# A change to a kernel

A Trainium2 kernel in raw Bass. Each change is traced through the code before it is run; then its result is given, and at the end why.

## The inputs

From the reference program:

~~~python
kernel_name = 'mk_lm_tower_d1_tok_ids256_r4_664faf'
~~~

The reference program's inputs, by name, type and shape:

~~~text
x: int32 [2, 2048]
L0_tok_emb_2: float32 [125000, 64]
L0_tok_emb_3: float32 [125000, 64]
L0_tok_emb_4: float32 [125000, 64]
L0_attn_Wk1: float32 [64, 64]
L0_attn_bk1: float32 [64]
L0_attn_Wk2: float32 [64, 64]
L0_attn_bk2: float32 [64]
L0_attn_Wq1: float32 [64, 64]
L0_attn_bq1: float32 [64]
L0_attn_Wq2: float32 [64, 64]
L0_attn_bq2: float32 [64]
L0_attn_Wv: float32 [64, 64]
L0_attn_bv: float32 [64]
L0_attn_ln_w: float32 [64]
L0_attn_ln_b: float32 [64]
L0_attn_Wo: float32 [64, 64]
L0_attn_bo: float32 [64]
L0_ffn_w1s: float32 [255, 64]
L0_ffn_b1s: float32 [255]
L0_ffn_w2s: float32 [255, 64, 64]
L0_ffn_b2s: float32 [255, 64]
~~~

## The kernel

This version passes the check below. Parts that the changes do not touch are left out, as marked.

~~~python
from contextlib import ExitStack
import concourse.bass as bass
from concourse import mybir
F32 = mybir.dt.float32
BF16 = mybir.dt.bfloat16
I32 = mybir.dt.int32
ALU = mybir.AluOpType
ACT = mybir.ActivationFunctionType
AXX = mybir.AxisListType.X
P = 128
B, T, D = 2, 2048, 64
K = 64
VOCAB = 125000
PRIME = 31
EPS = 1e-5
NT = B * T // P
TB = T // P
GT = 4
HP = GT // 2
NG = NT // GT
GN = GT * P
HN = HP * P
PAR = 64
NW = 9
GW = 32
TOKEN = 2 * D
PW = 2 * D + 2
CH = 4
NB = 3
S = P // 2
ND = PAR // 2
UNIT = 8
FU = PAR // UNIT
SU = 3
NU = FU + SU + 1
OVP = 72
OVD = OVP // 2
SLOTS = PAR * NT * P
OV0 = PAR * S
CLEAR = 3
FAR = 1 << 16
TWO_PI = 6.283185
ROUND = 12582912.0
GUESS = 1585597824.0
W01, W23, W45, W7, W6 = 0, 2, 10, 42, 106
NBLK = 170
CLS = 5 * D + GW
COLUMNS = [("ID", P), ("MASK", P), ("IOTA", P), ("FREQ", 1), ("OFF", 1), ("ANGLE", 1), ("ROUND", 1), ("EPS", NG // B * 3 * GT), ("W1", P), ("W2", P),
           ("WV", D), ("WO", D), ("HH", P), ("TREE", P), ("CLASS", P), ("B1", 1), ("B2K", 1), ("B2Q", 1), ("BNODE", 1),
           ("LNW", 1), ("LNB", 1), ("BV", D), ("BO", D), ("MEANROW", P), ("TURN", 1), ("KEEP", 1), ("LEAST", 1), ("LATER1", 1), ("LATER2", 1),
           ("SEL", 5 * P), ("TOKEN", NT), ("RANK", OVP)]
C = {}
C_ALL = 0
for _name, _n in COLUMNS:
    C[_name] = C_ALL
    C_ALL += _n
def summed(g):
    return GT - (g * GT + GT) // TB + g * GT // TB
class Chain:
    def __init__(self, eng, sem):
        self.eng, self.sem, self.n = eng, sem, 0
    def put(self, ins):
        self.n += 1
        ins.then_inc(self.sem, 1)
    def settle(self):
        self.eng.wait_ge(self.sem, self.n)
def build(nc, x, emb2, emb3, emb4, small, nodes, paths, turns, out):
    with ExitStack() as ctx:
        def sb(name, shape, dt=F32):
            return ctx.enter_context(nc.sbuf_tensor(name, shape, dt))
        def psum(name, shape):
            return ctx.enter_context(nc.psum_tensor(name, shape, F32))
        def sem(name):
            return ctx.enter_context(nc.semaphore(name))
        def sems(names):
            return [sem(n) for n in names.split()]
        xq0 = psum("xq0", [P, 512])
        hs0 = psum("hs0", [P, 512])
        mm = psum("mm", [P, 2, 512])
        sc = psum("sc", [P, GT, P])
        yp = psum("yp", [P, 2, 512])
        mr = psum("mr", [P, 512])
        cw = sb("cw", [P, C_ALL])
        def const(name, rows=P, n=None):
            return cw[0:rows, C[name]:C[name] + (n or dict(COLUMNS)[name])]
        ident, mask, iota = const("ID"), const("MASK"), const("IOTA")
        tri64 = sb("tri64", [P, P], BF16)
        ones64 = sb("ones64", [P, P], BF16)
        onesb = sb("onesb", [P, P], BF16)
        iotab = sb("iotab", [1, GT, PAR], BF16)
        sel = sb("sel", [P, 4, 5, P], BF16)
        claw = sb("claw", [P, P], BF16)
        w1d = sb("w1d", [P, P])
        lnwo = sb("lnwo", [D, D])
        lnb64 = sb("lnb64", [D, P])
        wpd = sb("wpd", [P, 2 * P])
        wqd = sb("wqd", [P, P])
        xi = sb("xi", [NT, 3 + P], I32)
        xf = sb("xf", [NT, 3 + P])
        hs = sb("hs", [P, 3, NT])
        hq = sb("hq", [P, 3, NT])
        idx = sb("idx", [P, 3, NT], I32)
        pages = sb("pages", [P, NT * 3 * D])
        emb = pages[:, 0:NT * 3 * D].rearrange("p (t j d) -> p t j d", t=NT, j=3)
        att = sb("att", [P, UNIT * 5 * D])
        tsum, xp = (att[:, n * 2 * GT * D:(n + 1) * 2 * GT * D].rearrange("p (b t d) -> p b t d", b=2, t=GT) for n in range(2))
        xT = att[:, 4 * GT * D:4 * GT * D + 2 * HN].rearrange("p (b s) -> p b s", b=2)
        yT, fT = (att[:, 4 * GT * D + n * HN:4 * GT * D + (n + 1) * HN] for n in (2, 3))
        xfin, rtmp = (att[:, 4 * GT * D + 4 * HN + n * GT * D:4 * GT * D + 4 * HN + (n + 1) * GT * D].rearrange("p (t d) -> p t d", t=GT)
                      for n in range(2))
        bn = sb("bn", [P, 3 * GT, 3])
        rv, ry, ra, rb = (sb(n, [P, 3 * GT]) for n in ("rv", "ry", "ra", "rb"))
        nbias = sb("nbias", [P, GT])
        scratch = sb("scratch", [P, 2 * 5 * GN])
        late = scratch[:, 3 * 2 * GN:]
        hid = late[:, 0:GN]
        xov = sb("xov", [P, OVD, PW])
        pay = xov[:, 0:NT, :]
        ph, pu, pr = (scratch[:, n * 2 * GN:(n + 1) * 2 * GN].rearrange("p (a s) -> p a s", a=2) for n in range(3))
        feat = sb("feat", [P, 2, 2, GN])
        kft, pt = (late[:, n * GN:(n + 1) * GN].rearrange("p (t f) -> p t f", t=GT) for n in (1, 2))
        st = late[:, 3 * GN:4 * GN].rearrange("p (t d) -> p t d", t=2 * GT)
        bits = sb("bits", [P, HN], BF16)
        h2 = pay[:, :, D:TOKEN]
        one = sb("one", [P, NT, PAR], BF16)
        lsum = sb("lsum", [P, PAR], BF16)
        lpart = sb("lpart", [P, PAR], BF16)
        row0 = sb("row0", [P, GT])
        idx1 = sb("idx1", [P, NT], I32)
        wf = sb("wf", [P, NBLK, D])
        path = sb("path", [D + 1, PAR, GW])
        xs = pages[:, 0:ND * PW].rearrange("p (a w) -> p a w", w=PW)
        spare = pages[:, ND * PW:]
        xo = spare[:, 0:4 * PW].rearrange("p (n w) -> p n w", n=4)
        yo = spare[:, 4 * PW:4 * PW + 4 * D].rearrange("p (n d) -> p n d", n=4)
        yTs = spare[:, 1024:1024 + 2 * P]
        vq = sb("vq", [P, OVD])
        wov = sb("wov", [P, SU, UNIT, CLS])
        wlast = att[:].rearrange("p (m d) -> p m d", m=UNIT)
        plast = sb("plast", [D + 1, 2, UNIT, GW])
        x1 = feat[:].rearrange("p a b s -> p (a b s)")[:, 0:NB * 4 * P].rearrange("p (b t s) -> p b t s", b=NB, t=4)
        xb = sb("xb", [P, NB, 4, P])
        la, ge, s6 = (sb(n, [P, P]) for n in ("la", "ge", "s6"))
        wvt, hcat = la[0:D, :], ge[0:D, :]
        g32, gr32 = (sb(n, [P, P]) for n in ("g32", "gr32"))
        g16, gr16 = (sb(n, [P, P], BF16) for n in ("g16", "gr16"))
        gT = sb("gT", [P, NB, P], BF16)
        zT = scratch[:].rearrange("p (b c s) -> p b c s", b=2, c=5)
        roi = sb("roi", [P, ND], I32)
        rot = sb("rot", [P, CH])
        iov = sb("iov", [P, OVD], I32)
        io4 = sb("io4", [P, 4], I32)
        onesf = sb("onesf", [P, PAR])
        cnt, oca, ocb, oce, occ, exc, cu, cv = (sb(n, [PAR, 1]) for n in ("cnt", "oca", "ocb", "oce", "occ", "exc", "cu", "cv"))
        ge1, page1 = (sb(n, [PAR, OVP]) for n in ("ge1", "page1"))
        ub, vb = (sb(n, [PAR, P]) for n in ("ub", "vb"))
        rowf = sb("rowf", [1, OVP])
        valid = sb("valid", [P, OVD])
        held = sb("held", [P, OVD], I32)
        pgi = sb("pgi", [1, OVP + 2], I32)
        pgs = sb("pgs", [1, OVP], I32)
        slots = nc.dram_tensor("slots", (SLOTS, PW), F32, kind="Internal").ap()
        s_ids, s_ident, s_small, s_wf, s_slot0, s_path = sems("s_ids s_ident s_small s_wf s_slot0 s_path")
        s_xs = [sem(f"s_xs{c}") for c in range(ND // CH)]
        g_clear, dv = sems("g_clear dv")
        d_ids, p_ids, d_idx, d_fold, p_fold, d_wvt, p_wp, d_ready = sems("d_ids p_ids d_idx d_fold p_fold d_wvt p_wp d_ready")
        g_emb = [sem(f"g_emb{g}") for g in range(NG)]
        g_scat = [sem(f"g_scat{g}") for g in range(NG)]
        d_ln1, d_phase, d_mask, d_state, d_keep, d_h2, d_xf = sems("d_ln1 d_phase d_mask d_state d_keep d_h2 d_xf")
        d_bits, d_one, d_rank, d_slot, d_count = sems("d_bits d_one d_rank d_slot d_count")
        p_xT, p_q, p_hid, p_sc, p_phk, p_phq, p_inc, p_y, p_wp2 = sems("p_xT p_q p_hid p_sc p_phk p_phq p_inc p_y p_wp2")
        p_kft, p_hT, p_node, p_mis, p_rank = sems("p_kft p_hT p_node p_mis p_rank")
        a_xp, a_xT, a_hid, a_tk, a_tq, a_turn, a_sin, a_kft, a_yT, a_fT, a_pay = sems(
            "a_xp a_xT a_hid a_tk a_tq a_turn a_sin a_kft a_yT a_fT a_pay")
        p_cnt, d_ovc, p_ovi, d_cmp, p_pg, d_pg, d_rows = sems("p_cnt d_ovc p_ovi d_cmp p_pg d_pg d_rows")
        s_turn, s_every, d_xo, d_iov = sems("s_turn s_every d_xo d_iov")
        s_more = [sem(f"s_more{n}") for n in range(SU)]
        s_wov = [sem(f"s_wov{n}") for n in range(SU)]
        s_plast, s_ploop, s_wlast, s_step = sems("s_plast s_ploop s_wlast s_step")
        p_x, a_xb, a_x, p_lg, a_lg, a_act, d_g, a_g16, d_gr, a_gr16, d_gT = sems("p_x a_xb a_x p_lg a_lg a_act d_g a_g16 d_gr a_gr16 d_gT")
        p_g, d_z, p_mm, a_y, p_y2, d_y = sems("p_g d_z p_mm a_y p_y2 d_y")
        d_yo, g_out, g_ov, g_turn, g_step = sems("d_yo g_out g_ov g_turn g_step")
        def bc_mid(ap, shape):
            return ap.unsqueeze(1).to_broadcast(shape)
        def tile(t):
            return slice(t * P, (t + 1) * P)
        def columns(n, count=1):
            return slice(n * S, (n + count) * S)
        def double_rows(u, n):
            return xs[:, 4 * u + n, :] if u < FU else xov[:, 4 * (u - FU) + n, :] if u < NU - 1 else xo[:, n, :]
        def page_path(u, m, looped):
            return path[:, UNIT * u + m, :] if u < FU else wov[0:D + 1, u - FU, m, 5 * D:] if u < NU - 1 else plast[:, looped, m, :]
        def page_weights(u, m, c):
            return (wov[:, u - FU] if u < NU - 1 else wlast)[:, m, c * D:(c + 1) * D]
        def tiles(g):
            return slice(g * GT, (g + 1) * GT)
        def half(h):
            return slice(h * D, (h + 1) * D)
        ids = x.rearrange("b t -> (b t)")
        xps, qps = xq0[:, 0:HN], xq0[:, HN:2 * HN]
        hps, nodeps = hs0[:, 0:HN], hs0[:, HN:2 * HN]
        yps, incps = yp[:, 0, 0:HN], yp[:, 0, HN:2 * HN].rearrange("p (t d) -> p t d", t=GT)
        wps = yp[:, 1].rearrange("p (t w) -> p t w", t=GT)
        misps, rankps = mr[:, 0:GT * PAR], mr[:, GT * PAR:2 * GT * PAR]
        tp, lgps = xq0, hs0
        tp1, lgps1 = sc[:].rearrange("p a b -> p (a b)"), mr
        gps = [mm[:].rearrange("p a b -> p (a b)"), yp[:].rearrange("p a b -> p (a b)")]
        zps = sc[:].rearrange("p a b -> p (a b)")[:, 0:2 * P]
        backps = mr[:, 0:4 * D].rearrange("p (j h d) -> p j h d", j=2, h=2)
        ovps = sc[:].rearrange("p a b -> p (a b)")
        rows_out = out.rearrange("b t d -> (b t) d")
        block = ctx.enter_context(nc.Block())
        @block.sync
        def _(sp):
            rows = ids.rearrange("(n p) -> n p", p=P)
            sp.dma_start(xi[0:NT, 3:3 + P], rows).then_inc(s_ids, 16)
            sp.dma_start(cw[:, P:C_ALL], small[:, P:C_ALL]).then_inc(s_small, 16)
            flat = slots[0:CLEAR * OV0].rearrange("(q a) d -> q (a d)", q=P)
            quarter = (NBLK + 3) // 4
            width, zero = CLEAR * OV0 // P * PW, wf[:].rearrange("p b d -> p (b d)")[:, NBLK * D - OV0 // P * PW // 2:]
            sp.wait_ge(g_clear, 1)
            for n in range(2 * CLEAR):
                w = width // (2 * CLEAR)
                sp.wait_ge(g_emb[n // 2], 16 * 3 * GT)
                sp.dma_start(flat[:, n * w:(n + 1) * w], zero[:, 0:w]).then_inc(s_slot0, 16)
            for n in range(4):
                b0, b1 = n * quarter, min(NBLK, (n + 1) * quarter)
                sp.wait_ge(g_emb[n + CLEAR], 16 * 3 * GT)
                if n == 2:
                    sp.wait_ge(s_slot0, 32 * CLEAR)
                sp.dma_start(wf[:, b0:b1, :].rearrange("p b d -> p (b d)"), nodes[:, b0 * D:b1 * D]).then_inc(s_wf, 16)
            sp.wait_ge(g_emb[6], 16 * 3 * GT)
            sp.dma_start(path[:].rearrange("p a w -> p (a w)"), paths).then_inc(s_path, 16)
            for g in range(NG):
                sp.wait_ge(g_scat[g], 16 * GT)
            first = slots[0:OV0].rearrange("(q a) d -> q a d", q=S)
            for c in range(ND // CH):
                for h in range(2):
                    sp.dma_start(xs[h * S:(h + 1) * S, c * CH:(c + 1) * CH, :],
                                 first[:, h * ND + c * CH:h * ND + (c + 1) * CH, :]).then_inc(s_xs[c], 16)
            sp.wait_ge(d_pg, 1)
            nt = sp.value_load(pgi[0:1, OVP + 1:OVP + 2], min_val=1, max_val=OVD // 4 - SU - 1)
            def starts(first):
                return nc.values_load_multi_w_load_instructions(pgs[0:1, bass.ds(first, UNIT)], [mybir.EngineType.SP], min_val=0,
                                                                max_val=SLOTS - OV0 + PAR - 1)[1]
            def page_rows(start):
                return slots[bass.ds(start, S, step=PAR), :]
            for u in range(SU):
                for m, start in enumerate(starts(u * UNIT)):
                    sp.dma_start(xov[half(m % 2), 4 * u + m // 2, :], page_rows(start)).then_inc(s_more[u], 16)
            with sp.Fori(0, nt) as j:
                for m, start in enumerate(starts(j * UNIT + SU * UNIT)):
                    sp.dma_start(xov[half(m % 2), bass.ds(j * 4 + (4 * SU + m // 2), 1), :],
                                 page_rows(start).unsqueeze(1)).then_inc(s_turn, 16)
                sp.wait_ge(s_turn, j * (16 * UNIT) + 16 * UNIT)
                sp.sem_inc(s_step, 1)
            sp.sem_inc(s_every, 1)
            def classes(first):
                return nc.values_load_multi_w_load_instructions(pgi[0:1, bass.ds(first, UNIT)], [mybir.EngineType.SP], min_val=0,
                                                                max_val=PAR - 1)[1]
            def weights(c):
                return turns[bass.ds(c * P, P), 0:5 * D]
            def columns_of(c):
                return turns[bass.ds(c * P, D + 1), 5 * D:CLS]
            for u in range(SU):
                for m, c in enumerate(classes(u * UNIT)):
                    sp.dma_start(wov[:, u, m, :], turns[bass.ds(c * P, P), :]).then_inc(s_wov[u], 16)
            last = classes(SU * UNIT)
            for m, c in enumerate(last):
                sp.dma_start(plast[:, 0, m, :], columns_of(c)).then_inc(s_plast, 16)
            for m, c in enumerate(last):
                sp.dma_start(wlast[:, m, :], weights(c)).then_inc(s_wlast, 16)
            with sp.Fori(0, nt) as j:
                later = classes(j * UNIT + (SU + 1) * UNIT)
                sp.wait_ge(p_lg, j + NU)
                sp.sem_inc(s_step, 1)
                for m, c in enumerate(later):
                    sp.dma_start(plast[:, 1, m, :], columns_of(c)).then_inc(s_ploop, 16)
                sp.wait_ge(p_mm, j + NU)
                sp.sem_inc(s_step, 1)
                for m, c in enumerate(later):
                    sp.dma_start(wlast[:, m, :], weights(c)).then_inc(s_wlast, 16)
        @block.gpsimd
        def _(pool):
            pool.memset(wf[:].rearrange("p b d -> p (b d)")[:, NBLK * D - OV0 // P * PW // 2:], 0.0).then_inc(g_clear, 1)
            pool.memset(pay[:, :, TOKEN:PW], 0.0).then_inc(g_clear, 1)
            pool.memset(xov[:, NT:OVD, :], 0.0).then_inc(g_clear, 1)
            def gather(g):
                for t in range(g * GT, (g + 1) * GT):
                    for j, table in enumerate((emb2, emb3, emb4)):
                        pool.indirect_dma_start(emb[:, t, j, :], None, table,
                                                bass.IndirectOffsetOnAxis(idx[:, j, t:t + 1], 0)).then_inc(g_emb[g], 16)
            def scatter(g):
                pool.wait_ge(d_slot, g + 1)
                pool.wait_ge(a_pay, g + 1)
                for t in range(g * GT, (g + 1) * GT):
                    pool.indirect_dma_start(slots, bass.IndirectOffsetOnAxis(idx1[:, t:t + 1], 0), pay[:, t, :], None,
                                            bounds_check=SLOTS - 1, oob_is_err=False).then_inc(g_scat[g], 16)
            pool.wait_ge(d_idx, 1)
            for g in range(NG):
                gather(g)
            pool.wait_ge(s_slot0, 32 * CLEAR)
            for g in range(NG):
                scatter(g)
            for g in range(NG):
                pool.wait_ge(g_scat[g], 16 * GT)
            pool.sem_inc(g_turn, 1)
            pool.wait_ge(d_pg, 1)
            nt = pool.value_load(pgi[0:1, OVP + 1:OVP + 2], min_val=1, max_val=OVD // 4 - SU - 1)
            def scatter_out(index, rows):
                return pool.indirect_dma_start(rows_out, bass.IndirectOffsetOnAxis(index, 0), rows, None,
                                               bounds_check=B * T - 1, oob_is_err=False)
            for n in range(ND):
                if n % 4 == 0:
                    pool.wait_ge(d_y, n // 4 + 1)
                scatter_out(roi[:, n:n + 1], xs[:, n, D:TOKEN]).then_inc(g_out, 16)
            pool.wait_ge(d_iov, 1)
            for n in range(4 * SU):
                if n % 4 == 0:
                    pool.wait_ge(d_y, FU + n // 4 + 1)
                scatter_out(iov[:, n:n + 1], xov[:, n, D:TOKEN]).then_inc(g_out, 16)
            with pool.Fori(0, nt) as j:
                pool.wait_ge(d_yo, j + 1)
                pool.sem_inc(g_step, 1)
                for n in range(4):
                    scatter_out(io4[:, n:n + 1], yo[:, n, :]).then_inc(g_ov, 16)
                pool.wait_ge(g_ov, j * 64 + 64)
                pool.sem_inc(g_turn, 1)
            pool.wait_ge(g_out, 16 * (ND + 4 * SU))
        @block.scalar
        def _(act):
            act.dma_start(xi[1:NT, 0:3], ids.rearrange("(n p) -> n p", p=P)[0:NT - 1, P - 3:P]).then_inc(s_ids, 16)
            act.dma_start(cw[:, 0:P], small[:, 0:P]).then_inc(s_ident, 16)
            act.wait_ge(s_small, 16)
            def centre(g):
                act.wait_ge(d_ln1, g + 1)
                if g >= 2:
                    act.wait_ge(p_y, g - 1)
                for t in range(GT):
                    ins = act.activation(xp[:, g % 2, t, :], tsum[:, g % 2, t, :], ACT.Identity, bias=nbias[:, t:t + 1], scale=ry[:, t:t + 1])
                ins.then_inc(a_xp, 1)
            def turn_x(g):
                act.wait_ge(p_xT, g + 1)
                act.copy(xT[:, g % 2, :], xps).then_inc(a_xT, 1)
            def hidden(g):
                act.wait_ge(p_hid, g + 1)
                act.activation(hid[:].rearrange("q (a h s) -> q h a s", h=2, s=P), mm[:, :, 0:HN].rearrange("q h (a s) -> q h a s", s=P),
                               ACT.Gelu, bias=const("B1")).then_inc(a_hid, 1)
            def phases(g):
                act.wait_ge(p_phq, g + 1)
                act.activation(ph[:, 1, :], mm[:, 0, :], ACT.Tanh, bias=const("B2Q")).then_inc(a_tq, 1)
                act.wait_ge(p_phk, g + 1)
                act.activation(ph[:, 0, :], mm[:, 1, :], ACT.Tanh, bias=const("B2K")).then_inc(a_tk, 1)
                act.wait_ge(a_tk, g + 1)
                act.wait_ge(a_tq, g + 1)
                act.activation(pu[:].bitcast(I32), ph[:], ACT.Identity, bias=const("OFF"), scale=const("FREQ")).then_inc(a_turn, 1)
            def features(g):
                act.wait_ge(d_phase, g + 1)
                if g >= 2:
                    act.wait_ge(p_y, g - 1)
                act.activation(feat[:, g % 2], pr[:], ACT.Sin, bias=const("ANGLE"), scale=TWO_PI).then_inc(a_sin, 1)
            def turn_k(g):
                act.wait_ge(p_kft, g + 1)
                if g:
                    act.wait_ge(p_inc, g)
                act.copy(kft[:], mm[:, 1, :].rearrange("p (t f) -> p t f", t=GT)).then_inc(a_kft, 1)
            def turn_y(g):
                act.wait_ge(p_y, g + 1)
                if g:
                    act.wait_ge(p_wp2, g)
                act.copy(yT[:], yps).then_inc(a_yT, 1)
            def turn_f(g):
                act.wait_ge(p_hT, g + 1)
                if g:
                    act.wait_ge(p_node, g)
                act.copy(fT[:], hps).then_inc(a_fT, 1)
            def payload(g):
                act.wait_ge(d_xf, g + 1)
                act.wait_ge(g_clear, 2)
                act.copy(pay[:, tiles(g), 0:D], xfin[:]).then_inc(a_pay, 1)
            for k in range(NG + 3):
                if 0 <= k - 1 < NG:
                    features(k - 1)
                if 0 <= k - 1 < NG:
                    turn_k(k - 1)
                if k < NG:
                    centre(k)
                if 0 <= k - 3 < NG:
                    payload(k - 3)
                    turn_f(k - 3)
                if k < NG:
                    turn_x(k)
                    hidden(k)
                    phases(k)
                if 0 <= k - 1 < NG:
                    turn_y(k - 1)
            def turn_pages(u, j=0):
                act.wait_ge(p_x, j + (u + 1))
                if u >= NB:
                    act.wait_ge(d_z, j * 4 + 4 * (u - NB + 1))
                    act.wait_ge(p_lg, j + (u - NB + 1))
                xT4 = (tp1 if u == 1 else tp)[0:D, :].rearrange("p (a b) -> p a b", a=4)
                act.copy(xb[0:D, u % NB], xT4).then_inc(a_xb, 1)
                return xT4
            def left_half(u, xT4):
                act.copy(x1[0:D, u % NB], xT4)
            def right_half(u, xT4):
                act.copy(x1[D:P, u % NB], xT4).then_inc(a_x, 1)
            def both_halves(u, xT4):
                left_half(u, xT4)
                right_half(u, xT4)
            def gates(u, j=0):
                lg = lgps1 if u == 1 else lgps
                act.wait_ge(p_lg, j + (u + 1))
                if u:
                    act.wait_ge(d_g, j + u)
                act.activation(la[:], lg[:, 0:P], ACT.Abs)
                act.activation(s6[:], lg[:, P:2 * P], ACT.Identity, bias=const("KEEP"), scale=const("TURN")).then_inc(a_lg, 1)
                act.wait_ge(a_lg, j + (u + 1))
                act.activation(ge[:], la[:], ACT.Gelu).then_inc(a_act, 1)
            def split(u, j=0):
                act.wait_ge(d_g, j + (u + 1))
                act.copy(g16[:], g32[:]).then_inc(a_g16, 1)
            def split_rest(u, j=0):
                act.wait_ge(d_gr, j + (u + 1))
                if u:
                    act.wait_ge(d_gT, j + u)
                act.copy(gr16[:], gr32[:]).then_inc(a_gr16, 1)
            def results(u, j=0):
                act.wait_ge(p_mm, j + (u + 1))
                if u:
                    act.wait_ge(p_y2, j + u)
                act.copy(yTs[:], zps).then_inc(a_y, 1)
            act.activation(la[0:1, 0:1], const("ROUND", 1), ACT.Gelu).then_inc(a_act, 1)
            turned = [turn_pages(0)]
            gates(0)
            left_half(0, turned[0])
            split(0)
            turned.append(turn_pages(1))
            split_rest(0)
            right_half(0, turned[0])
            gates(1)
            both_halves(1, turned[1])
            split(1)
            split_rest(1)
            for u in range(NU + 1):
                if u >= 2:
                    results(u - 2)
                if 2 <= u + 1 < NU:
                    split_rest(u + 1)
                if u + 2 < NU:
                    both_halves(u + 2, turn_pages(u + 2))
                    gates(u + 2)
                    split(u + 2)
            nt = act.value_load(pgi[0:1, OVP + 1:OVP + 2], min_val=1, max_val=OVD // 4 - SU - 1)
            with act.Fori(0, nt) as j:
                u = NU - 1
# ... lines 458 to 464 left out
        def _(pe):
# ... lines 466 to 482 left out
            def scores(g):
                pe.wait_ge(a_sin, g + 1)
                pe.wait_ge(a_tk, g + 1)
                for t in range(GT):
                    last = pe.transpose(mm[:, 1, tile(t)], feat[:, g % 2, 0, tile(t)], ident)
                last.then_inc(p_kft, 1)
                if g:
                    pe.wait_ge(d_mask, g)
                for t in range(GT):
                    last = pe.matmul(sc[:, t, :], feat[:, g % 2, 0, tile(t)], feat[:, g % 2, 1, tile(t)], start=True, stop=True)
                last.then_inc(p_sc, 1)
            def ranks(g):
                pe.wait_ge(d_one, g + 1)
                if g:
                    pe.wait_ge(d_rank, g)
                    pe.wait_ge(d_count, g)
                own = one[:, tiles(g), :].rearrange("p t c -> p (t c)")
                pe.matmul(rankps, tri64[:], own, start=True, stop=False)
                for u in range(GT - 1):
                    pe.matmul(rankps[:, (u + 1) * PAR:], ones64[:], bc_mid(one[:, g * GT + u, :], [P, GT - 1 - u, PAR]), start=False, stop=False)
                if g:
                    pe.matmul(rankps, ones64[:], bc_mid(lsum[:], [P, GT, PAR]), start=False, stop=False)
                pe.matmul(rankps, onesb[0:1, :], iotab[:].rearrange("p t c -> p (t c)"), start=False, stop=True).then_inc(p_rank, 1)
            def turn_x(g):
                pe.wait_ge(a_xp, g + 1)
                if g:
                    pe.wait_ge(a_xT, g)
                    pe.wait_ge(d_keep, g)
                for p in range(HP):
                    last = pe.transpose(xps[:, tile(p)], xp[:, g % 2, 2 * p:2 * p + 2, :].rearrange("q t d -> q (t d)"), ident)
                last.then_inc(p_xT, 1)
            def increments(g):
                pe.wait_ge(a_kft, g + 1)
                if g:
                    pe.wait_ge(a_yT, g)
                    pe.wait_ge(d_state, g)
                count = summed(g)
                for u in range(count):
                    last = pe.matmul(incps[:, u:count, :], kft[:, u, :], bc_mid(xp[:, g % 2, u, :], [P, count - u, D]),
                                     start=(u == 0), stop=(u == count - 1))
                last.then_inc(p_inc, 1)
            def hidden(g):
                pe.wait_ge(a_xT, g + 1)
                if g == 0:
                    pe.wait_ge(d_ready, 1)
                else:
                    pe.wait_ge(a_kft, g)
                    pe.wait_ge(a_tq, g)
                for h in range(2):
                    last = pe.matmul(mm[:, h, 0:HN], w1d[half(h), :], xT[half(h), g % 2, :], start=True, stop=True)
                last.then_inc(p_hid, 1)
            def base(g):
                for p in range(HP):
                    last = pe.matmul(qps[:, tile(p)], xT[:, g % 2, tile(p)], wqd[:], start=True, stop=True)
                last.then_inc(p_q, 1)
            def turn_h(g):
                pe.wait_ge(d_xf, g + 1)
                if g:
                    pe.wait_ge(a_fT, g)
                    pe.wait_ge(d_bits, g)
                for p in range(HP):
                    last = pe.transpose(hps[:, tile(p)], xfin[:, 2 * p:2 * p + 2, :].rearrange("q t d -> q (t d)"), ident)
                last.then_inc(p_hT, 1)
            def attend(g):
                pe.wait_ge(d_mask, g + 1)
                pe.wait_ge(d_state, g + 1)
                for p in range(HP):
                    pair = [(h, 2 * p + h, g * GT + 2 * p + h) for h in range(2)]
                    for h, t, n in pair:
                        last = pe.matmul(yps[half(h), tile(p)], xp[:, g % 2, t, :], pt[:, t, :], start=True, stop=(n % TB == 0))
                    for h, t, n in pair:
                        if n % TB:
                            last = pe.matmul(yps[half(h), tile(p)], st[:, (n - 1) % (2 * GT), :], feat[:, g % 2, 1, tile(t)], start=False, stop=True)
                last.then_inc(p_y, 1)
            def phases(g):
                pe.wait_ge(a_hid, g + 1)
                pe.matmul(mm[:, 0, :], cw[D:P, C["W2"]:C["W2"] + P], hid[D:P, :], start=True, stop=True).then_inc(p_phq, 1)
                pe.matmul(mm[:, 1, :], const("W2", D), hid[0:D, :], start=True, stop=True).then_inc(p_phk, 1)
            def node_scores(g):
                pe.wait_ge(a_fT, g + 1)
                pe.matmul(nodeps, const("TREE"), fT[:], start=True, stop=True).then_inc(p_node, 1)
            def project(g):
                pe.wait_ge(a_yT, g + 1)
                if g:
                    pe.wait_ge(d_h2, g)
                for p in range(HP):
                    last = pe.matmul(yp[:, 1, p * 2 * P:(p + 1) * 2 * P], yT[:, tile(p)], wpd[:], start=True, stop=True)
                last.then_inc(p_wp2, 1)
            def classes(g):
                pe.wait_ge(d_bits, g + 1)
                if g:
                    pe.wait_ge(d_rank, g)
                for p in range(HP):
                    last = pe.matmul(misps[:, tile(p)], bits[:, tile(p)], claw[:], start=True, stop=True)
                last.then_inc(p_mis, 1)
            def keep_busy(count, bank=mm[:, 0, :]):
                for _ in range(count):
                    pe.matmul(bank, tri64[:], sel[:, 0, 0:4, :].rearrange("p c s -> p (c s)"), start=True, stop=True)
# ... lines 581 to 649 left out
            def spread(u, n, j=0):
                pe.wait_ge(d_gT, j + (u + 1))
                if 4 * u + n > 1:
                    pe.wait_ge(d_z, j * 4 + (4 * u + n - 1))
                for c in range(5):
                    last = pe.matmul(gps[n % 2][:, tile(c)], sel[:, n, c, :], gT[:, u % NB, :], start=True, stop=True)
                last.then_inc(p_g, 1)
            def node_products(u, part, j=0):
# ... lines 658 to 662 left out
                def product(h, c, weights, first, count, stop):
                    rows = P if c < 4 else D + NW
                    return pe.matmul(zps[half(h), columns(first - 4 * h, count)], weights[0:rows], z[0:rows, c, columns(first, count)],
                                     start=(c == 0), stop=stop)
                if u < FU:
# ... lines 668 to 685 left out
            def turn_back(u, j=0):
                pe.wait_ge(a_y, j + (u + 1))
                if u == NU - 1:
                    pe.wait_ge(d_y, NU - 1)
                elif u:
                    pe.wait_ge(d_y, u)
                for i in range(2):
                    last = pe.transpose(backps[:, i].rearrange("p h d -> p (h d)"), yTs[:, tile(i)], ident)
                last.then_inc(p_y2, 1)
# ... lines 695 to 717 left out
            turn_back(NU - 2)
            nt = pe.value_load(pgi[0:1, OVP + 1:OVP + 2], min_val=1, max_val=OVD // 4 - SU - 1)
            with pe.Fori(0, nt) as j:
                u = NU - 1
# ... lines 722 to 731 left out
        def _(dve):
# ... lines 733 to 795 left out
            def embed(g):
                t0, par = g * GT, g % 2
                dve.wait_ge(g_emb[g], 16 * 3 * GT)
                if g >= 2:
                    dve.wait_ge(a_xp, g - 1)
                if t0 % TB == 0:
                    for j in range(3):
                        put(dve.memset(emb[0:j + 1, t0, j, :], 0.0))
                    settle()
                put(dve.tensor_tensor(tsum[:, par], emb[:, t0:t0 + GT, 0, :], emb[:, t0:t0 + GT, 1, :], ALU.add))
                settle()
                put(dve.tensor_tensor(tsum[:, par], tsum[:, par], emb[:, t0:t0 + GT, 2, :], ALU.add))
            def reduce_phase(g):
                dve.wait_ge(a_turn, g + 1)
                if g:
                    dve.wait_ge(a_sin, g)
                dve.scalar_tensor_tensor(out=pr[:], in0=ph[:], scalar=const("FREQ"), in1=pu[:].bitcast(I32), op0=ALU.mult,
                                         op1=ALU.subtract).then_inc(d_phase, 1)
            def place(g):
# ... lines 815 to 828 left out
            def statistics(n, src):
                for t in range(0, GT, 2):
                    put(dve.bn_stats(bn[:, n * GT + t:n * GT + t + 2, :].rearrange("p t k -> p (t k)"),
                                     src[:, t:t + 2, :].rearrange("p t d -> p d t")))
            def layernorms(a, r, f):
# ... lines 834 to 843 left out
                if a >= 1:
                    dve.wait_ge(a_xp, min(a, NG))
                put(dve.tensor_scalar(y.bitcast(I32), v.bitcast(I32), -0.5, GUESS, ALU.mult, ALU.add))
                settle()
                put(dve.tensor_tensor(a2, y, y, ALU.mult))
# ... lines 849 to 883 left out
            def causal(g):
                dve.wait_ge(p_sc, g + 1)
                if g:
                    dve.wait_ge(p_y, g)
                dve.tensor_tensor(pt[:], sc[:], bc_mid(mask, [P, GT, P]), ALU.mult).then_inc(d_mask, 1)
            def keep(g):
                dve.wait_ge(p_q, g + 1)
                dve.scalar_tensor_tensor(out=h2[:, tiles(g), :], in0=tsum[:, g % 2], scalar=0.25, in1=qps.rearrange("p (t d) -> p t d", t=GT),
                                         op0=ALU.mult, op1=ALU.add).then_inc(d_keep, 1)
            def state(g):
                dve.wait_ge(p_inc, g + 1)
                t0, count = g * GT, summed(g)
                first = t0 % (2 * GT)
                new = st[:, first:first + count, :]
                if t0 % TB == 0:
                    ins = dve.tensor_copy(new, incps[:, 0:count, :])
                else:
                    dve.wait_ge(d_state, g)
                    old = st[:, (t0 - 1) % (2 * GT), :]
                    ins = dve.tensor_tensor(new, incps[:, 0:count, :], bc_mid(old, [P, count, D]), ALU.add)
                ins.then_inc(d_state, 1)
            def choices(g):
                dve.wait_ge(p_node, g + 1)
                if g:
                    dve.wait_ge(p_mis, g)
                dve.tensor_scalar(bits[:], nodeps, const("BNODE"), 0.0, ALU.add, ALU.is_gt).then_inc(d_bits, 1)
            def member(g):
                dve.wait_ge(p_mis, g + 1)
                dve.tensor_single_scalar(one[:, tiles(g), :].rearrange("p t c -> p (t c)"), misps, 0.0, op=ALU.is_equal).then_inc(d_one, 1)
# ... lines 913 to 963 left out
            put(dve.tensor_scalar(pgi[0:1, 0:OVP], ovps[0:1, 3 * P:3 * P + OVP], -1.0, 0.0, ALU.add, ALU.max))
            put(dve.tensor_scalar(pgi[0:1, OVP:OVP + 1], ovps[0:1, 3 * P + OVP:3 * P + OVP + 1], float(UNIT - 1 - SU * UNIT), float(UNIT),
                                  ALU.add, ALU.max))
            settle()
# ... lines 968 to 970 left out
            for h in range(2):
                rows = half(h)
                mine = lambda ap: ap[rows, h:h + OVP - 1:2]
                put(dve.tensor_tensor(valid[rows], mine(ovps[:, 0:OVP]), mine(rank1), ALU.is_ge))
# ... lines 975 to 977 left out
            def products(u, n, j=0):
                dve.wait_ge(p_g, j * 4 + (4 * u + n + 1))
                dve.wait_ge(a_x, j + (u + 1))
                if n == 0 and u >= 2:
                    dve.wait_ge(p_mm, j + (u - 1))
                z, w = zT[:, u % 2, :, tile(n)], gps[n % 2][:, 0:5 * P].rearrange("p (c s) -> p c s", c=5)
                dve.tensor_tensor(z[:, 0:4, :], w[:, 0:4, :], bc_mid(x1[:, u % NB, n, :], [P, 4, P]), ALU.mult)
                dve.tensor_tensor(z[:, 4, :], w[:, 4, :], xb[:, u % NB, n, :], ALU.mult).then_inc(d_z, 1)
            def tokens(c):
                dve.wait_ge(s_xs[c], 32)
                src = xs[:, c * CH:(c + 1) * CH, TOKEN]
                settle()
                put(dve.tensor_scalar(rot[:], src, 0.0, float(FAR + 1), ALU.is_equal, ALU.mult))
                settle()
                put(dve.scalar_tensor_tensor(out=roi[:, c * CH:(c + 1) * CH], in0=src, scalar=-1.0, in1=rot[:], op0=ALU.add, op1=ALU.add))
            def tokens_alone(rows, doubles):
                count = 4
                return dve.tensor_tensor(rows.bitcast(I32), xov[:, doubles, :].bitcast(I32),
                                         held[:, doubles].unsqueeze(2).to_broadcast([P, count, PW]), ALU.bitwise_and)
            def finish(u, j=0):
                dve.wait_ge(p_y2, j + (u + 1))
                by_half = lambda rows: rows.rearrange("p (h i) d -> p h i d", h=2)
                back = backps.rearrange("p i h d -> p h i d")
                if u == NU - 1:
                    dve.tensor_tensor(by_half(yo[:]), by_half(xov[:, bass.ds(j * 4 + 4 * SU, 4), D:TOKEN]), back, ALU.add).then_inc(d_yo, 1)
                else:
                    h = by_half((xs if u < FU else xov)[:, 4 * (u % FU):4 * (u % FU) + 4, D:TOKEN])
                    dve.tensor_tensor(h, h, back, ALU.add).then_inc(d_y, 1)
            def gates(u, j=0):
                dve.wait_ge(a_act, j + (u + 2))
                if u:
                    dve.wait_ge(a_g16, j + u)
                dve.scalar_tensor_tensor(out=g32[:], in0=s6[:], scalar=const("LEAST"), in1=ge[:], op0=ALU.is_gt,
                                         op1=ALU.mult).then_inc(d_g, 1)
            def gates_rest(u, j=0):
                dve.wait_ge(a_g16, j + (u + 1))
                if u:
                    dve.wait_ge(a_gr16, j + u)
                dve.scalar_tensor_tensor(out=gr32[:], in0=g16[:], scalar=const("LATER1"), in1=g32[:], op0=ALU.mult,
                                         op1=ALU.add).then_inc(d_gr, 1)
            def gates_last(u, j=0):
                dve.wait_ge(a_gr16, j + (u + 1))
                if u >= NB:
                    dve.wait_ge(p_g, j * 4 + 4 * (u - NB + 1))
                dve.scalar_tensor_tensor(out=gT[:, u % NB, :], in0=gr16[:], scalar=const("LATER2"), in1=gr32[:], op0=ALU.mult,
                                         op1=ALU.add).then_inc(d_gT, 1)
# ... lines 1024 to 1027 left out
            for n in range(4 * NU):
# ... lines 1029 to 1042 left out
                if n in (14, 16, 18):
                    dve.wait_ge(s_more[n // 2 - 7], 16 * UNIT)
                    tokens_alone(xov[:, 2 * n - 28:2 * n - 24, :], slice(2 * n - 28, 2 * n - 24)).then_inc(d_rows, 1)
                if n == 18:
                    dve.wait_ge(s_every, 1)
                    dve.wait_ge(g_clear, 3)
                    tokens_alone(xo[:], slice(4 * SU, 4 * SU + 4)).then_inc(d_xo, 1)
                    dve.wait_ge(d_rows, SU)
                    put(dve.tensor_tensor(vq[:].bitcast(I32), xov[:, :, TOKEN].bitcast(I32), held[:], ALU.bitwise_and))
                    settle()
                    put(dve.scalar_tensor_tensor(out=vq[:], in0=vq[:], scalar=-float(FAR + 1), in1=valid[:], op0=ALU.add, op1=ALU.mult))
# ... lines 1054 to 1056 left out
            dve.wait_ge(d_iov, 1)
            nt = dve.value_load(pgi[0:1, OVP + 1:OVP + 2], min_val=1, max_val=OVD // 4 - SU - 1)
            with dve.Fori(0, nt) as j:
                u = NU - 1
                dve.wait_ge(p_x, j + NU)
                tokens_alone(xo[:], bass.ds(j * 4 + 4 * SU + 4, 4)).then_inc(d_xo, 1)
                dve.wait_ge(g_turn, j + 1)
                dve.tensor_copy(io4[:], iov[:, bass.ds(j * 4 + 4 * SU, 4)])
                finish(u, j)
                dve.wait_ge(p_g, j * 4 + 4 * NU)
# ... lines 1067 to 1071 left out
def CLASS_OF(np):
    k = np.arange(PAR)
    return 2 * (k % ND) + k // ND
def lay_out_small(np, w):
    a = np.zeros((P, C_ALL), np.float32)
# ... lines 1077 to 1107 left out
    for n in range(2):
        half = slice(n * D, (n + 1) * D)
        a[:D, C["HH"] + n * D:C["HH"] + (n + 1) * D] = centre
        a[half, C["TREE"] + n * D:C["TREE"] + n * D + PAR - 1] = w["w1s"][:PAR - 1].T
        a[half, C["BNODE"]][:PAR - 1] = w["b1s"][:PAR - 1]
        a[n * D + PAR - 1, C["BNODE"]] = 1.0
        miss = a[half, C["CLASS"] + n * D:C["CLASS"] + (n + 1) * D]
        for level in range(6):
            right = (c >> (5 - level)) & 1
# ... lines 1117 to 1127 left out
    a[:D, C["LNW"]], a[:D, C["LNB"]] = w["ln_w"], w["ln_b"]
    return a
def lay_out_nodes(np, w2s, b2s):
    a = np.zeros((P, NBLK, D), np.float32)
# ... lines 1132 to 1143 left out
    a[D + 8, W6:W6 + PAR] = b2s[63 + p]
    return a.reshape(P, NBLK * D)
def lay_out_paths(np, w1s, b1s):
    a = np.zeros((D + 1, PAR, GW), np.float32)
    p = np.arange(PAR)
    nodes = [(1 << level) - 1 + (p >> (6 - level)) for level in range(6)] + [127 + 2 * p, 128 + 2 * p, 63 + p]
    for part in range(3):
        for n, node in enumerate(nodes):
            a[:D, :, part * NW + n] = w1s[node].T
            a[D, :, part * NW + n] = b1s[node]
    return a.reshape(D + 1, PAR * GW)
def lay_out_turns(np, nodes, paths):
    nodes, paths = nodes.reshape(P, NBLK, D), paths.reshape(D + 1, PAR, GW)
    p = CLASS_OF(np)
    a = np.zeros((PAR, P, CLS), np.float32)
    for c, blk in enumerate((W01 + (p >> 5), W23 + (p >> 3), W45 + (p >> 1), W7 + p, W6 + p)):
        a[:, :, c * D:(c + 1) * D] = nodes[:, blk].transpose(1, 0, 2)
    a[:, :D + 1, 5 * D:] = paths[:, p].transpose(1, 0, 2)
    return a.reshape(PAR * P, CLS)
def kernel(**inputs):
    import numpy as np
# ... lines 1165 to 1176 left out
    args = [nc.dram_tensor(n, a.shape, mybir.dt.from_np(a.dtype), kind="ExternalInput").ap() for n, a in arrays.items()]
    out = nc.dram_tensor("out", (B, T, D), F32, kind="ExternalOutput").ap()
    build(nc, *args, out)
    return run(nc, [arrays], core_ids=[0]).results[0]["out"]
~~~

## The check

Each version is built for the chip and then run in the instruction-level simulator with its race detector on. The run must end, and the outputs must be finite and agree with the reference within bounds. A version can fail by a data race, a semaphore race, a deadlock, NaN or inf, wrong values, a read of memory that it has not written, or a refusal by the build. The simulator fills memory that was never written with NaN and refuses most reads of bytes that still belong to an earlier tile.

## Change 1, to the kernel above

~~~diff
--- before.py
+++ after.py
@@ -37,7 +37,7 @@
 OVD = OVP // 2
 SLOTS = PAR * NT * P
 OV0 = PAR * S
-CLEAR = 3
+CLEAR = 1
 FAR = 1 << 16
 TWO_PI = 6.283185
 ROUND = 12582912.0
@@ -244,13 +244,13 @@
                 return nc.values_load_multi_w_load_instructions(pgs[0:1, bass.ds(first, UNIT)], [mybir.EngineType.SP], min_val=0,
                                                                 max_val=SLOTS - OV0 + PAR - 1)[1]
             def page_rows(start):
-                return slots[bass.ds(start, S, step=PAR), :]
+                return slots[bass.ds(start, S, step=PAR), :].bitcast(I32)
             for u in range(SU):
                 for m, start in enumerate(starts(u * UNIT)):
-                    sp.dma_start(xov[half(m % 2), 4 * u + m // 2, :], page_rows(start)).then_inc(s_more[u], 16)
+                    sp.dma_start(xov[half(m % 2), 4 * u + m // 2, :].bitcast(I32), page_rows(start)).then_inc(s_more[u], 16)
             with sp.Fori(0, nt) as j:
                 for m, start in enumerate(starts(j * UNIT + SU * UNIT)):
-                    sp.dma_start(xov[half(m % 2), bass.ds(j * 4 + (4 * SU + m // 2), 1), :],
+                    sp.dma_start(xov[half(m % 2), bass.ds(j * 4 + (4 * SU + m // 2), 1), :].bitcast(I32),
                                  page_rows(start).unsqueeze(1)).then_inc(s_turn, 16)
                 sp.wait_ge(s_turn, j * (16 * UNIT) + 16 * UNIT)
                 sp.sem_inc(s_step, 1)
~~~

### Trace

1. The diff, in order.
   - `CLEAR = 3` becomes 1. It touches `flat`, `width`, the clear loop, the `s_slot0` targets and the `g_emb[n + CLEAR]` index.
   - `page_rows` returns the `slots` view as I32.
   - The `xov` destinations of the `s_more` and `s_turn` DMAs become I32 as well.

2. Clear loop sizes. OV0 = 64*64 = 4096 rows, and PW = 130. `flat` is `slots[0:4096]`, with 32 rows per q and 4160 columns. `width` = 4160 and `w` = 4160//2 = 2080. `zero` starts at column 10880 - 2080 = 8800 and is 2080 wide. Trip n=0 writes 0:2080 and n=1 writes 2080:4160, so ranks 0..63 of every class are cleared. Ranks 64..191, cleared before, now get no zeros.

3. Do the semaphore counts agree? Two DMAs add 32 to `s_slot0`. Both waits are for `32 * CLEAR` = 32, the full total, so partial DMA completions cannot meet them. Both clears wait `g_emb[0]`. The `wf` loads wait `g_emb[1]` to `g_emb[4]` and the path load waits `g_emb[6]`; NG = 8, so every index exists and all the gathers are issued before pool waits on `s_slot0`. No cycle.

4. Could a `wf` load overwrite `zero` while a clear reads it? `quarter` = 43. The loads for n=0 and 1 end at block 86, column 5504, below 8800. At n=2 the line `sp.wait_ge(s_slot0, 32 * CLEAR)` precedes the rest, including n=3, blocks 129..170. Closed.

5. Scatter against clear. `pool.wait_ge(s_slot0, 32 * CLEAR)` precedes `scatter(0)`. SP waits for all of `g_scat` before it reads any page. DRAM order holds.

6. Are the I32 views legal? Both sides are 4 bytes and both are I32, so the HWDGE copy has no cast, which the Trainium skill reserves for GpSimd. The partition stays in dim 0 and the shapes are [64,130] or [64,1,130]. `tokens_alone` already bitcasts the dynamic slice of `xov`. The largest row is SLOTS-4096+63+63*64 = SLOTS-1, in bounds.

7. What does an overflow page now hold? `page_rows` takes 64 rows of one class, step 64. For ranks 64..127 only the rows that scatter filled are written; the rest are unwritten DRAM, NaN in the simulator. The I32 copy carries those bits into `xov` without float interpretation.

8. First SU units: `tokens_alone(xov[:, 2*n-28:2*n-24, :], ...)` at n = 14, 16, 18 covers doubles 0..3, 4..7 and 8..11 after `s_more[...]` reaches 128. It ANDs whole rows in place with `held`, bitwise on I32, so unheld rows become zero if the mask is 0 there; the lines that fill `held` are left out. `finish` for units 8..10 then reads masked rows. Closed on that mask.

9. `vq` ANDs the token column as I32 with `held` before any float use. That closes too.

10. Looped units: `tokens_alone(xo[:], slice(4*SU, 4*SU+4))` writes to `xo`, a separate buffer, so `xov` doubles 12 and up remain raw. Transposes and products use `xo` and stay clean. Who else reads raw `xov`? `finish` with u == NU-1 = 11:
    `dve.tensor_tensor(by_half(yo[:]), by_half(xov[:, bass.ds(j * 4 + 4 * SU, 4), D:TOKEN]), back, ALU.add)`.
    It takes F32 columns 64..127 directly. At j=0 these are doubles 12..15, at j=1 doubles 16..19, and on the last trip 4*nt+8 to 4*nt+11. No mask lies between the page DMA and this add.

11. With three cleared page ranks, an unfilled row at ranks 64..191 gave 0 + back. Now it gives NaN + back = NaN in `yo`. The loop runs at least once (`min_val=1`), and each unit has eight pages. A real page that is not full supplies unwritten rows. Starts of unused page entries come from left-out lines, so whether a loop of only unused pages touches the uncleared rows is not shown.

12. Does the NaN reach `out`? `scatter_out(io4[:, n:n+1], yo[:, n, :])` uses bounds with `oob_is_err=False`, and unheld rows receive an index derived from `vq = (0 - 65537)*valid`, intended to fall out of range; the final lines are left out. Output rows may well stay finite. The NaN is still produced by a float VectorE instruction and moved as F32 `yo`, and the check names non-finite values on the way.

13. Weighing. Counts, ordering and the I32 copies hold. The fault is the unmasked float read in the looped `finish`, fed by rows that are no longer cleared. It depends on data only through whether an unfilled overflow page falls in the looped units. The forecast is a NaN on the way at that add; a pass remains possible if those pages avoid unwritten rows.

Verdict before the run: it produces NaN or inf (chance of passing: 35 in 100).

### Result

The version read memory that it had not written, or went out of bounds.

~~~text
RuntimeError: Attempt to read data for DRAM tensor slots accessed memory that's partially uninitialized
~~~

## Why change 1 failed

Another version passed the same check. Against the failing version:

~~~diff
--- before.py
+++ after.py
@@ -37,7 +37,7 @@
 OVD = OVP // 2
 SLOTS = PAR * NT * P
 OV0 = PAR * S
-CLEAR = 1
+CLEAR = 4
 FAR = 1 << 16
 TWO_PI = 6.283185
 ROUND = 12582912.0
@@ -244,13 +244,13 @@
                 return nc.values_load_multi_w_load_instructions(pgs[0:1, bass.ds(first, UNIT)], [mybir.EngineType.SP], min_val=0,
                                                                 max_val=SLOTS - OV0 + PAR - 1)[1]
             def page_rows(start):
-                return slots[bass.ds(start, S, step=PAR), :].bitcast(I32)
+                return slots[bass.ds(start, S, step=PAR), :]
             for u in range(SU):
                 for m, start in enumerate(starts(u * UNIT)):
-                    sp.dma_start(xov[half(m % 2), 4 * u + m // 2, :].bitcast(I32), page_rows(start)).then_inc(s_more[u], 16)
+                    sp.dma_start(xov[half(m % 2), 4 * u + m // 2, :], page_rows(start)).then_inc(s_more[u], 16)
             with sp.Fori(0, nt) as j:
                 for m, start in enumerate(starts(j * UNIT + SU * UNIT)):
-                    sp.dma_start(xov[half(m % 2), bass.ds(j * 4 + (4 * SU + m // 2), 1), :].bitcast(I32),
+                    sp.dma_start(xov[half(m % 2), bass.ds(j * 4 + (4 * SU + m // 2), 1), :],
                                  page_rows(start).unsqueeze(1)).then_inc(s_turn, 16)
                 sp.wait_ge(s_turn, j * (16 * UNIT) + 16 * UNIT)
                 sp.sem_inc(s_step, 1)
~~~

The real cause is `CLEAR = 1`. The sync queue then zeroes `slots[0:4096]`, ranks 0 to 63 of each class. With 3 it zeroed 12288 rows, ranks 0 to 191. Rows above rank 63 now get bytes only from `scatter`.

A page DMA reads `slots[bass.ds(start, S, step=PAR), :]`, 64 rows of one class. On an overflow page that is not full, some rows were scattered and others never written, which fits "partially uninitialized". The loads into `xs` stay inside the cleared 4096 rows, so the refused read is one of the `s_more` or `s_turn` page loads, the only other reads of `slots` in the printed code; the message does not say which. `.bitcast(I32)` changes the element type, not whether the bytes were written.

The deciding rule comes from the message and the stated check: a read of DRAM that was never written is refused at the read, before any mask runs.

`CLEAR = 4` zeroes 16384 rows, ranks 0 to 255, and cures the read for pages inside that range; the same run also removes the bitcasts and does not separate the two, but an element type writes no bytes, so their removal cannot be the cure. Whether a chip would suffer is open: the stale rows are meant to be masked or dropped, but the lines filling `held` and the final index are left out (not run).

The trace in hindsight. The forecast was wrong: it put the failure at the float add in `finish`, while the run stopped at a read of `slots`.

Step 7 decided it, finding the unwritten rows of partly filled pages, then went false with "The I32 copy carries those bits into `xov`": the copy is refused.

Step 4 is false at "blocks 129..170": `NBLK` is 170, so the last block is 169.

Step 10 reads the code truly, but steps 11 to 13 followed NaN past a stop already met. Steps 8 and 9 closed on masks that run only after the refused read. Step 13 is false at "the I32 copies hold", and in making the fault depend only on the looped units, since a partly written page in the first `SU` units would be refused as well. Steps 8, 11 and 12 leaned on left-out lines. The result settles that some page touches uncleared rows, but not which queue trip, nor the masking. The unmasked `xov` read in `finish` also stands in the passing version, with zeros beneath it there in cleared ranks.

To carry over. When a clear of a DRAM buffer is shortened, check every DMA that reads it for rows no scatter fills; under this check a later mask or an integer view does not excuse the read.
